# A change to a kernel

A Trainium2 kernel in raw Bass for eight cores. Each change is traced through the code before it is run; then its result is given, and at the end why.

## The inputs

From the reference program:

~~~python
kernel_name = 'mk_flamingo_gated_d1_seqx_r4_00dab9'
~~~

The reference program's inputs, by name, type and shape, before any split over the cores:

~~~text
x: float32 [4, 512, 512]
ctx_512: float32 [4, 512, 128]
g_xattn: float32 [1]
g_ffn: float32 [1]
L0_xattn_Wq: float32 [512, 512]
L0_xattn_Wkv_expand: float32 [1024, 128]
L0_xattn_Wout: float32 [512, 512]
L0_ffn_w_gating: float32 [2, 512, 2048]
L0_ffn_w_linear: float32 [2048, 512]
~~~

## The kernel

This version passes the check below. Parts that the changes do not touch are left out, as marked.

~~~python
from contextlib import ExitStack
import concourse.bass as bass
from concourse import mybir
F32 = mybir.dt.float32
F16 = mybir.dt.float16
BF16 = mybir.dt.bfloat16
FP8 = mybir.dt.float8e4
U16 = mybir.dt.uint16
I32 = mybir.dt.int32
ALU = mybir.AluOpType
ACT = mybir.ActivationFunctionType
AX = mybir.AxisListType
CORES = 8
P = 128
HEADS = 4
HD = P // HEADS
HALF = P // 2
ROWS = 3
EPS = 1e-5
MASKED = -1.0e30
DUMMY = 1.0e4
A_SCALE = 2.0**-8
BITS_MAGIC = 1.5 * 2.0**30
LEAST_BINADE = 1.5 * 2.0**-6
TO_THREE_BITS = 2.0**20
HIGHEST_BITS = 0x4040
def flamingo_core(nc, x, ctxT, key_weight, g_xattn, g_ffn, wqT, wkvT, woT, w_gating, w_linear, out):
    T, D = x.shape
    L, S = ctxT.shape
    F = w_linear.shape[0]
    TT, KT, KD, GROUPS, FT = T // P, S // P, D // P, D // P, F // P
    SCALE = float(HD) ** -0.5
    assert L == P and T == 256 and S == 2 * T and D == 512 and F == 2048
    MAX_UNITS = [(0, 1), (1, 0), (0, 0), (0, 2), (0, 3), (1, 2), (1, 1), (1, 3)]
    PAIR_SLOTS = [0, 1, 2, 0, 1, 2, 0, 1, 2, 0, 1, 2, 0, 1, 0, 1]
    HEAD_PAIRS = [(0, 1), (2, 3)]
    NEG_BATCHES = [(slice(0, 5), 4), (slice(5, 8), 7)]
    UNITS = [(0, (0, 1)), (0, (2, 3)), (1, (0, )), (1, (1, )), (1, (2, )), (1, (3, ))]
    KEY_COLUMNS = [[(1, HALF, slice(0, HALF)), (0, 0, slice(HALF, HALF + P))],
                   [(3, HALF, slice(0, HALF)), (2, 0, slice(HALF, HALF + P)), (1, 0, slice(HALF + P, HALF + 2 * P)),
                    (0, 0, slice(HALF + 2 * P, HALF + 3 * P))]]
    WIDTHS = [HALF + P, 3 * P + HALF]
    ADDED = (2, 3, 4)
    WIDTH = 1024
    SLICES, PARTS = F // WIDTH, 6
    CHUNKS = SLICES * PARTS
    CHUNK = 2 * WIDTH
    LANDED = [16 * (1 + (c % PARTS < 4)) for c in range(CHUNKS)]
    QUERIES = [(1, slice(0, P)), (0, slice(0, T)), (2, slice(0, T)), (3, slice(0, T)), (1, slice(P, T))]
    HALF_D = D // 2
    PIECE = CHUNK // 2
    PIECES = 2 * CHUNKS
    DVE_PIECES = (8, 9, 10, 11)
    ACT_PIECES = [n for n in range(PIECES) if n not in DVE_PIECES]
    WARM_UP, KEEP_WARM = 9, 8
    PAIRS = FT // 2
    SPLIT, LAST = 5, PAIRS - 1
    STEPS = ([(jp, tt, 1) for tt in range(TT) for jp in range(SPLIT)] + [(jp, 0, TT) for jp in range(SPLIT, LAST)]
             + [(LAST, tt, 1) for tt in range(TT)])
    OUT_PARTS = [(tt, c, c + D // 2) for tt in range(TT) for c in (0, D // 2)]
    OUTS = len(OUT_PARTS)
    SLICE_PAIRS = PAIRS // SLICES
    with ExitStack() as stack:
        def sb(name, shape, dt):
            return stack.enter_context(nc.sbuf_tensor(name, shape, dt))
        def sem(name):
            return stack.enter_context(nc.semaphore(name))
        wq = sb("wq", [P, KD, D], F32)
        wkv = sb("wkv", [P, 2 * D], F32)
        wk, wv = wkv[:, 0:D], wkv[:, D:2 * D]
        wo = sb("wo", [P, KD, D], F32)
        w_raw = sb("w_raw", [P, CHUNKS, CHUNK], F32)
        w_up = sb("w_up", [P, SLICES, 2, KD, WIDTH], FP8)
        w_down = sb("w_down", [P, FT, D], FP8)
        x_res = sb("x_res", [P, TT, D], F32)
        normed = sb("normed", [P, TT, D], F32)
        hT = sb("hT", [P, KD, T], F32)
        ctx = sb("ctx", [P, S], F32)
        kT = sb("kT", [P, GROUPS, S], F32)
# ... lines 80 to 87 left out
        attT = sb("attT", [P, GROUPS, T], F32)
        h2T = sb("h2T", [P, KD, T], FP8)
        ident = sb("ident", [P, P], F32)
        ident_bf = sb("ident_bf", [P, P], BF16)
# ... lines 92 to 109 left out
        out_tile = values[:, 0:TT, :]
        probs = [[probs0, wq[:, 0:3, :].rearrange("p k o -> p (k o)").rearrange("p (h n c) -> p h n c", h=HEADS, n=2)],
                 probs1]
        normed_8 = hT[:, 0, :].bitcast(FP8).rearrange("p (i d) -> p i d", i=TT)
        added = [hT[:, 2:4, :].rearrange("p k t -> p (k t)").rearrange("p (h t) -> p h t", h=HEADS),
                 normed[:, 0, :].rearrange("p (h t) -> p h t", h=HEADS)]
        inverse = normed[:, 1, :].rearrange("p (i t) -> p i t", i=2)
        seen_bits = ctx[:, :].bitcast(I32)
        binades = kT[:, 0:2, :].rearrange("p g s -> p (g s)").bitcast(BF16)
        quad_a = stack.enter_context(nc.psum_tensor("quad_a", [P, HEADS, 512], F32))
        quad_b = stack.enter_context(nc.psum_tensor("quad_b", [P, HEADS, 512], F32))
        ps_keys = [quad_a[:, g, :] for g in range(GROUPS)]
        ps_hT = [[quad_b[:, 0, 0:T], quad_b[:, 1, 0:T]], [quad_a[:, 0, 0:T], quad_a[:, 0, T:2 * T]]]
        ps_max = [quad_a[:, 0:2, :], quad_a[:, 2:4, :], quad_b[:, 0:2, :]]
        ps_small = quad_b[:, 2, :]
        ps_queries = [quad_b[:, b, :] for b in (3, 2, 2, 3, 3)]
        ps_values = [quad_b[:, b, :] for b in (3, 2, 2, 3)]
        ps_neg = [quad_b[:, 2, :], quad_a[:, 3, :]]
        ps_scores = quad_b
        ps_att = [quad_a[:, 0, :], quad_a[:, 1, :]]
        ps_out = [quad_a[:, 2, :], quad_a[:, 3, :]]
        ps_h2T = ps_out
        ps_y = ps_att
        ps_bits = quad_a[:, 2, 0:1]
        const_step, consts_ready = sem("const_step"), sem("consts_ready")
        small_in, small_ps, weights_ready, gates_ready, dummy_ready = (
            sem(n) for n in ("small_in", "small_ps", "weights_ready", "gates_ready", "dummy_ready"))
        x_in = [sem(f"x_in{i}") for i in range(TT)]
        ctx_in, wk_landed, wv_landed, wq_first, wo_landed = (
            sem(n) for n in ("ctx_in", "wk_landed", "wv_landed", "wq_first", "wo_landed"))
        wq_second = sem("wq_second")
        chunk_in = [sem(f"chunk_in{c}") for c in range(CHUNKS)]
        conv_dve, conv_act = sem("conv_dve"), sem("conv_act")
        ln1_stats, ln1_rstd, h1_ready = sem("ln1_stats"), sem("ln1_rstd"), sem("h1_ready")
        ln2_stats, ln2_rstd, h2_ready = sem("ln2_stats"), sem("ln2_rstd"), sem("h2_ready")
        hT_copied = sem("hT_copied")
        h1T_ps, hT_ready, h2T_ps, h2T_ready = (sem(n) for n in ("h1T_ps", "hT_ready", "h2T_ps", "h2T_ready"))
        k_ps, k_ready, q_ps, q_ready, v_ps, v_ready = (
            sem(n) for n in ("k_ps", "k_ready", "q_ps", "q_ready", "v_ps", "v_ready"))
        max_ps, max_ready, neg_step, neg_ps, neg_ready = (
            sem(n) for n in ("max_ps", "max_ready", "neg_step", "neg_ps", "neg_ready"))
        scores_ps, exp_ready, tri_ready, pv_done = (
            sem(n) for n in ("scores_ps", "exp_ready", "tri_ready", "pv_done"))
        add_step, added_ready = sem("add_step"), sem("added_ready")
        inverse_ready, att_ready = sem("inverse_ready"), sem("att_ready")
        proj_ps, x2_ready = sem("proj_ps"), sem("x2_ready")
        up_ps, gelu_ready, act_step, act_ready = (sem(n) for n in ("up_ps", "gelu_ready", "act_step", "act_ready"))
        y_ps, y_ready, out_ready, out_stored = sem("y_ps"), sem("y_ready"), sem("out_ready"), sem("out_stored")
        bits_joined, bits_folded, bits_ready, bits_ps, finite_known = (
            sem(n) for n in ("bits_joined", "bits_folded", "bits_ready", "bits_ps", "finite_known"))
        binade_step, piece_sum, pieces_rounded = sem("binade_step"), sem("piece_sum"), sem("pieces_rounded")
        general_gate_ps, general_ff1_ps, general_gelu, general_step, general_act = (
            sem(n) for n in ("general_gate_ps", "general_ff1_ps", "general_gelu", "general_step", "general_act"))
        general_y_ps, general_y, general_out, general_stored = (
            sem(n) for n in ("general_y_ps", "general_y", "general_out", "general_stored"))
        block = stack.enter_context(nc.Block())
        def chunk_home(c):
            m, part = c // PARTS, c % PARTS
            if part < 4:
                return w_up[:, m, part // 2, part % 2 * 2:part % 2 * 2 + 2, :].rearrange("p k f -> p (k f)")
            j = KD * (2 * m + part - 4)
            return w_down[:, j:j + KD, :].rearrange("p j d -> p (j d)")
        def piece_home(n):
            return chunk_home(n // 2)[:, PIECE * (n % 2):PIECE * (n % 2) + PIECE]
        def piece_raw(n):
            return w_raw[:, n // 2, PIECE * (n % 2):PIECE * (n % 2) + PIECE]
        def wait_converted(queue, first, end):
            act_done = [n for n in ACT_PIECES if first <= n < end]
            dve_done = [n for n in DVE_PIECES if first <= n < end]
            if act_done:
                queue.wait_ge(conv_act, ACT_PIECES.index(act_done[-1]) + 1)
            if dve_done:
                queue.wait_ge(conv_dve, DVE_PIECES.index(dve_done[-1]) + 1)
        def rounded_bf(c, width):
            return w_raw[:, c, :].bitcast(BF16)[:, 1::2].rearrange("p (a b) -> p a b", b=width)
        def unit_places(i):
            tt, groups = UNITS[i]
            return tt, groups, probs[tt][i % 2]
        def step_places(n):
            jp, tt, tiles = STEPS[n]
            t = slice(P * tt, P * (tt + tiles))
            if tiles == 1:
                bank = quad_b[:, 2 * (jp % 2) + tt if jp == LAST else n % 4, :]
                both = bank.rearrange("p (i j t) -> p i j t", i=2, j=2)
            else:
                first = 2 * (jp % 2)
                both = quad_b[:, first:first + 2, :].rearrange("p i (j t) -> p i j t", j=2)
            return both[:, 0], both[:, 1], gelu[n % 2][:, :, t], aT[:, 2 * jp:2 * jp + 2, t]
        def free_after(n):
            jp, tt, tiles = STEPS[n]
            if jp < SPLIT:
                return max(n - 3, 0)
            pair = jp - SPLIT
            return 2 * SPLIT - 2 + 2 * pair if pair < 2 else 2 * SPLIT + pair - 1
        def unless_finite(queue, general_path):
            queue.wait_ge(finite_known, 1)
            finite = queue.value_load(all_finite[0:1, 0:1], min_val=0, max_val=1)
            with queue.If(finite == 0):
                general_path()
        @block.sync
        def _(sp):
            def load_chunk(c):
                m, part = c // PARTS, c % PARTS
                if part < 4:
                    k = part % 2 * 2 * P
                    dst = w_raw[:, c, :].rearrange("p (k f) -> p k f", k=2)
                    for f in (0, WIDTH // 2):
                        src = w_gating[part // 2, k:k + 2 * P, WIDTH * m + f:WIDTH * m + f + WIDTH // 2]
                        sp.dma_start(dst[:, :, f:f + WIDTH // 2], src.rearrange("(k p) f -> p k f", p=P)
                                     ).then_inc(chunk_in[c], 16)
                else:
                    j = D * (2 * m + part - 4)
                    sp.dma_start(w_raw[:, c, :].rearrange("p (j d) -> p j d", d=D),
                                 w_linear[j:j + D, :].rearrange("(j p) d -> p j d", p=P)).then_inc(chunk_in[c], 16)
            sp.dma_start(ctx[:, :], ctxT).then_inc(ctx_in, 16)
            sp.dma_start(wk, wkvT[:, 0:D]).then_inc(wk_landed, 16)
            sp.dma_start(x_res[:, 0, :], x[0:P, :]).then_inc(x_in[0], 16)
            sp.dma_start(x_res[:, 1, :], x[P:2 * P, :]).then_inc(x_in[1], 16)
            sp.dma_start(small[:, 0:P], key_weight.rearrange("p o -> o p")).then_inc(small_in, 16)
            for i, g_in in enumerate((g_xattn, g_ffn)):
                sp.dma_start(small[:, P + i:P + i + 1], g_in.rearrange("(o a) -> o a", o=1)).then_inc(small_in, 16)
            sp.dma_start(wv, wkvT[:, D:2 * D]).then_inc(wv_landed, 16)
            sp.dma_start(wq[:, :, 0:HALF_D], wqT[:, 0:HALF_D].rearrange("(k p) o -> p k o", p=P)).then_inc(wq_first, 16)
            sp.dma_start(wq[:, :, HALF_D:D], wqT[:, HALF_D:D].rearrange("(k p) o -> p k o", p=P)).then_inc(wq_second, 16)
            for c in range(CHUNKS):
                if c == 5:
                    sp.dma_start(wo[:, :, :], woT.rearrange("(k p) o -> p k o", p=P)).then_inc(wo_landed, 16)
                load_chunk(c)
            for i, (tt, c0, c1) in enumerate(OUT_PARTS):
                sp.wait_ge(out_ready, i + 1)
                sp.dma_start(out[P * tt:P * tt + P, c0:c1], out_tile[:, tt, c0:c1]).then_inc(out_stored, 16)
            def general_path():
                for tt in range(TT):
                    sp.wait_ge(general_out, tt + 1)
                    sp.dma_start(out[P * tt:P * tt + P, :], out_tile[:, tt, :]).then_inc(general_stored, 16)
                sp.wait_ge(general_stored, 16 * TT)
            unless_finite(sp, general_path)
            sp.wait_ge(out_stored, 16 * OUTS)
        @block.tensor
        def _(pe):
            def transpose_tile(tt):
                for i, dst in enumerate(ps_hT[tt]):
                    for k in (2 * i, 2 * i + 1):
                        last = nc.tensor.transpose(dst[:, P * (k % 2):P * (k % 2) + P], normed[:, tt, P * k:P * k + P],
                                                   ident[:, :])
                    last.then_inc(h1T_ps, 1)
            def turn(tt):
                pe.wait_ge(h2_ready, tt + 1)
                for k in range(KD):
                    last = nc.tensor.matmul(ps_h2T[tt][:, P * k:P * k + P], normed_8[:, tt, P * k:P * k + P],
                                            ident_8[:, :], start=True, stop=True)
                last.then_inc(h2T_ps, 1)
            def by_head(bank, weights, moving, first, final):
                for h in range(HEADS):
                    last = nc.tensor.matmul(bank[HD * h:HD * h + HD, :], weights[:, h::HEADS], moving, start=first,
                                            stop=final, tile_position=(0, HD * h), skip_group_check=True)
                return last
            def spread_small():
                nc.tensor.matmul(ps_small[:, 0:1], small[:, 0:P], ones[0:1, 0:1], start=True, stop=True)
                nc.tensor.matmul(ps_small[:, 1:3], ones[0:1, :], small[:, P:P + 2], start=True, stop=True
                                 ).then_inc(small_ps, 1)
            def project_keys(g):
                by_head(ps_keys[g], wk[:, P * g:P * g + P], ctx[:, :], True, True).then_inc(k_ps, 1)
            def project_queries(i):
                g, t = QUERIES[i]
                for k in range(KD):
                    last = by_head(ps_queries[i][:, 0:t.stop - t.start], wq[:, k, P * g:P * g + P], hT[:, k, t], k == 0,
                                   k == KD - 1)
                last.then_inc(q_ps, 1)
            def project_values(kt):
                nc.tensor.matmul(ps_values[kt], ctx[:, P * kt:P * kt + P], wv[:, :], start=True, stop=True
                                 ).then_inc(v_ps, 1)
            def max_pair(i):
                tt, g = MAX_UNITS[i // 2]
                before = [j for j in range(i) if PAIR_SLOTS[j] == PAIR_SLOTS[i]]
                if before:
                    pe.wait_ge(max_ready, before[-1] + 1)
                for h in HEAD_PAIRS[i % 2]:
                    rows = slice(HD * h, HD * h + HD)
                    last = nc.tensor.matmul(ps_max[PAIR_SLOTS[i]][:, h % 2, 0:2 * P * (tt + 1)],
                                            qT[rows, g, P * tt:P * tt + P], kT[rows, g, 0:2 * P * (tt + 1)],
                                            start=True, stop=True)
                last.then_inc(max_ps, 1)
            def max_unit(u):
                max_pair(2 * u)
                max_pair(2 * u + 1)
            def transpose_negated(batch):
                pe.wait_ge(neg_step, 4 * (batch + 1))
                dst, tiles = ps_neg[batch].bitcast(BF16), NEG_BATCHES[batch][0]
                for i, tile in enumerate(range(tiles.start, tiles.stop)):
                    last = nc.tensor.transpose(dst[:, P * i:P * i + P], neg[:, tile, :, :].rearrange("p h r -> p (h r)"),
                                               ident_bf[:, :])
                last.then_inc(neg_ps, 1)
            def scores_unit(i):
                if i > 0:
                    pe.wait_ge(exp_ready, 2 * i)
                tt, groups, _ = unit_places(i)
                first = True
                for n, g in enumerate(groups):
                    for kt, q, columns in KEY_COLUMNS[tt]:
                        dst = slice(WIDTHS[tt] * n + columns.start, WIDTHS[tt] * n + columns.stop)
                        for h in range(HEADS):
                            rows = slice(HD * h, HD * h + HD)
                            nc.tensor.matmul(ps_scores[:, h, dst], kT[rows, g, P * kt:P * kt + P],
                                             qT[rows, g, P * tt + q:P * tt + P], start=first, stop=False,
                                             skip_group_check=True)
                        first = False
                tiles = slice(GROUPS * tt + groups[0], GROUPS * tt + groups[0] + len(groups))
                for is_all in (False, True):
                    for h in range(HEADS):
                        rows = slice(HD * h, HD * h + ROWS)
                        dst = ps_scores[:, h, 0:WIDTHS[tt] * len(groups)].rearrange("p (n c) -> p n c", n=len(groups))
                        moving = negT[rows, tiles, 0 if is_all else HALF:P]
                        if not is_all:
                            dst = dst[:, :, 0:HALF]
                        elif tt == 0:
                            dst = dst[:, :, HALF:HALF + P]
                        else:
                            dst = dst[:, 0, HALF:HALF + 3 * P].rearrange("p (k t) -> p k t", k=3)
                            moving = moving.broadcast_to([ROWS, 3, P])
                        last = nc.tensor.matmul(dst, ones_bf[rows, :], moving, start=False, stop=True,
                                                skip_group_check=True, tile_position=(HD * h, 0))
                last.then_inc(scores_ps, 1)
            def values_unit(i):
                pe.wait_ge(tri_ready, i + 1)
                tt, groups, weights = unit_places(i)
                bank = ps_att[i % 2]
                for n, g in enumerate(groups):
                    tiles = sorted(KEY_COLUMNS[tt])
                    for kt, q, columns in tiles:
                        for is_sum in (False, True):
                            if is_sum and i in ADDED:
                                continue
                            for h in range(HEADS):
                                c = P * g + HD * h
                                weight = ones[:, 0:HD] if is_sum else values[:, kt, c:c + HD]
                                dst = slice(T * is_sum + P * n + q, T * is_sum + P * n + P)
                                last = nc.tensor.matmul(bank[HD * h:HD * h + HD, dst], weight,
                                                        weights[:, h, n, columns],
                                                        start=(kt == 0 and not is_sum),
                                                        stop=(kt == tiles[-1][0]),
                                                        tile_position=(0, HD * h), skip_group_check=True)
                if i not in ADDED:
                    last.then_inc(pv_done, 1)
            def added_unit(i):
                pe.wait_ge(added_ready, ADDED.index(i) + 1)
                for h in range(HEADS):
                    last = nc.tensor.matmul(ps_att[i % 2][HD * h:HD * h + HD, T:T + P], ones[:, 0:HD],
                                            added[i % 2][:, h, :], start=False, stop=True,
                                            tile_position=(0, HD * h), skip_group_check=True)
                last.then_inc(pv_done, 1)
            def project_out(g, tt):
                last = nc.tensor.matmul(ps_out[tt], attT[:, g, P * tt:P * tt + P], wo[:, g, :], start=(g == 0),
                                        stop=(g == GROUPS - 1))
                if g == GROUPS - 1:
                    last.then_inc(proj_ps, 1)
            def up(n):
# ... lines 367 to 369 left out
                gates, factors, _, _ = step_places(n)
                for i, dst in enumerate((gates, factors)):
                    for jj in range(2):
                        m, f = jp // SLICE_PAIRS, P * ((2 * jp + jj) % (2 * SLICE_PAIRS))
                        for k in range(KD):
                            last = nc.tensor.matmul(dst[:, jj, :], w_up[:, m, i, k, f:f + P],
                                                    h2T[:, k, P * tt:P * (tt + tiles)],
                                                    start=(k == 0), stop=(k == KD - 1))
                last.then_inc(up_ps, 1)
            def down(n):
                jp, first, tiles = STEPS[n]
                pe.wait_ge(act_ready, n + 1)
                for tt in range(first, first + tiles):
                    for j in (2 * jp, 2 * jp + 1):
                        last = nc.tensor.matmul(ps_y[tt], aT[:, j, P * tt:P * tt + P], w_down[:, j, :],
                                                start=(j == 0), stop=(j == FT - 1))
                        if j == FT - 1:
                            last.then_inc(y_ps, 1)
            def keep_busy(bank, times):
                for _ in range(times):
                    nc.tensor.matmul(bank[:, 0:P], ones[:, :], ones[:, :], start=True, stop=True)
            pe.wait_ge(const_step, 3)
            keep_busy(quad_b[:, 3, :], WARM_UP)
            pe.wait_ge(ctx_in, 16)
            pe.wait_ge(wk_landed, 16)
            for g in range(GROUPS):
                project_keys(g)
# ... lines 397 to 403 left out
            transpose_tile(1)
            pe.wait_ge(wq_first, 16)
            pe.wait_ge(hT_ready, 1)
            pe.wait_ge(hT_copied, 1)
# ... lines 408 to 414 left out
            max_unit(0)
            pe.wait_ge(wv_landed, 16)
            project_values(0)
            pe.wait_ge(q_ready, 2)
# ... lines 419 to 423 left out
            project_queries(3)
            pe.wait_ge(q_ready, 3)
            max_unit(3)
            project_values(1)
            pe.wait_ge(q_ready, 4)
            max_unit(4)
            project_queries(4)
            max_unit(5)
            pe.wait_ge(v_ready, 2)
            project_values(2)
            pe.wait_ge(q_ready, 5)
            project_values(3)
            pe.wait_ge(v_ready, 3)
            transpose_negated(0)
            max_unit(6)
            pe.wait_ge(neg_ready, 1)
            pe.wait_ge(v_ready, KT)
            pe.wait_ge(max_ready, 12)
            scores_unit(0)
            max_unit(7)
            scores_unit(1)
            pe.wait_ge(max_ready, 15)
            values_unit(0)
            transpose_negated(1)
            scores_unit(2)
            values_unit(1)
            pe.wait_ge(neg_ready, 2)
            scores_unit(3)
            pe.wait_ge(wo_landed, 16)
            pe.wait_ge(att_ready, 1)
            project_out(0, 0)
            project_out(1, 0)
            values_unit(2)
            scores_unit(4)
            added_unit(2)
            pe.wait_ge(att_ready, 2)
            project_out(2, 0)
            project_out(3, 0)
            values_unit(3)
            scores_unit(5)
            added_unit(3)
            pe.wait_ge(att_ready, 3)
            project_out(0, 1)
            values_unit(4)
            pe.wait_ge(att_ready, 4)
            project_out(1, 1)
            added_unit(4)
            turn(0)
            values_unit(5)
            pe.wait_ge(exp_ready, 2 * len(UNITS))
            wait_converted(pe, 0, 8)
            pe.wait_ge(h2T_ready, 1)
            up(0)
            pe.wait_ge(att_ready, 5)
            project_out(2, 1)
            pe.wait_ge(att_ready, 6)
            project_out(3, 1)
# ... lines 481 to 485 left out
            down(1)
            wait_converted(pe, 2 * PARTS, 2 * PARTS + 8)
            up(4)
            wait_converted(pe, 10, 12)
# ... lines 490 to 494 left out
            up(6)
            wait_converted(pe, 2 * PARTS + 8, 2 * PARTS + 10)
            down(4)
            up(7)
# ... lines 499 to 509 left out
            down(10)
            wait_converted(pe, 2 * PARTS + 10, 2 * PARTS + 12)
            down(11)
            pe.wait_ge(bits_ready, 2)
# ... lines 514 to 516 left out
            def general_slice(m):
                if m == 0:
                    pe.wait_ge(y_ready, OUTS)
                pe.wait_ge(pieces_rounded, PARTS * (m + 1))
                for jp in range(SLICE_PAIRS * m, SLICE_PAIRS * (m + 1)):
                    first = 2 * (jp - SLICE_PAIRS * m)
                    if jp >= 2:
                        pe.wait_ge(general_step, jp - 1)
                    for i, done in ((0, general_gate_ps), (1, general_ff1_ps)):
                        for jj in range(2):
                            j = first + jj
                            for k in range(KD):
                                last = nc.tensor.matmul(quad_b[:, 2 * (jp % 2) + i, T * jj:T * jj + T],
                                                        rounded_bf(PARTS * m + 2 * i + k // 2, WIDTH)[
                                                            :, k % 2, P * j:P * j + P],
                                                        h2T[:, k, :], start=(k == 0), stop=(k == KD - 1))
                        last.then_inc(done, 1)
                    pe.wait_ge(general_act, jp + 1)
                    for jj in range(2):
                        j = 2 * jp + jj
                        for tt in range(TT):
                            last = nc.tensor.matmul(ps_y[tt], aT[:, j, P * tt:P * tt + P],
                                                    rounded_bf(PARTS * m + 4 + j // KD % 2, D)[:, j % KD, :],
                                                    start=(j == 0), stop=(j == FT - 1))
                if m == SLICES - 1:
# ... lines 542 to 548 left out
        def _(act):
            def copy(dst, src, done):
                nc.scalar.activation(dst, src, ACT.Copy).then_inc(done, 1)
            def keys_copy(g):
                act.wait_ge(k_ps, g + 1)
                copy(kT[:, g, :], ps_keys[g], k_ready)
            def queries_copy(i):
                act.wait_ge(q_ps, i + 1)
                g, t = QUERIES[i]
                copy(qT[:, g, t], ps_queries[i][:, 0:t.stop - t.start], q_ready)
            def values_copy(kt):
                act.wait_ge(v_ps, kt + 1)
                copy(values[:, kt, :], ps_values[kt], v_ready)
            def negated_copy(batch):
                act.wait_ge(neg_ps, batch + 1)
                tiles = NEG_BATCHES[batch][0]
                copy(negT[:, tiles, :].rearrange("p i t -> p (i t)"),
                     ps_neg[batch].bitcast(BF16)[:, 0:P * (tiles.stop - tiles.start)], neg_ready)
            def exp_unit(i):
                tt, groups, weights = unit_places(i)
                scores = ps_scores[:, :, 0:len(groups) * WIDTHS[tt]].rearrange("p h (n c) -> p h n c", n=len(groups))
                first = KEY_COLUMNS[tt][-1][2].start
                act.wait_ge(scores_ps, i + 1)
                if i >= 4:
                    act.wait_ge(pv_done, i - 1)
                nc.scalar.activation(weights[:, :, :, 0:first], scores[:, :, :, 0:first], ACT.Exp, scale=SCALE
                                     ).then_inc(exp_ready, 1)
                nc.scalar.activation(weights[:, :, :, first:WIDTHS[tt]], scores[:, :, :, first:WIDTHS[tt]], ACT.Exp,
                                     bias=dummy_bias[:, 0:1], scale=SCALE).then_inc(exp_ready, 1)
            def convert(n):
                act.wait_ge(chunk_in[n // 2], LANDED[n // 2])
                nc.scalar.activation(piece_home(n), piece_raw(n), ACT.Copy, saturate=False).then_inc(conv_act, 1)
            def second_layernorm(tt):
                act.wait_ge(h2T_ps, tt + 1)
                nc.scalar.activation(h2T[:, :, P * tt:P * tt + P], ps_h2T[tt].rearrange("p (k t) -> p k t", k=KD),
                                     ACT.Copy, saturate=False).then_inc(h2T_ready, 1)
            def gelu_step(n):
                gates, _, gelus, _ = step_places(n)
                act.wait_ge(up_ps, n + 1)
                if n >= 2:
                    act.wait_ge(act_step, n - 1)
                nc.scalar.activation(gelus, gates, ACT.Gelu_apprx_tanh).then_inc(gelu_ready, 1)
            for g in range(GROUPS):
                keys_copy(g)
            act.wait_ge(small_ps, 1)
            copy(weights0[:, :], ps_small[:, 0:1], weights_ready)
            nc.scalar.activation(gate[:, :], ps_small[:, 1:3], ACT.Tanh).then_inc(gates_ready, 1)
            act.wait_ge(h1T_ps, 2)
            copy(hT[:, 2:4, 0:P], ps_hT[0][1].rearrange("p (k t) -> p k t", k=2), hT_copied)
            act.wait_ge(h1T_ps, 4)
            copy(hT[:, :, P:2 * P], quad_a[:, 0, :].rearrange("p (k t) -> p k t", k=KD), hT_copied)
            queries_copy(0)
            queries_copy(1)
            values_copy(0)
            queries_copy(2)
            convert(0)
            queries_copy(3)
            convert(1)
            values_copy(1)
# ... lines 608 to 613 left out
            convert(4)
            act.wait_ge(dummy_ready, 1)
            exp_unit(0)
            convert(5)
# ... lines 618 to 628 left out
            exp_unit(5)
            act.wait_ge(gates_ready, 1)
            nc.scalar.activation(table_loader[:, :], gate[:, 0:1], ACT.Gelu_apprx_tanh)
            convert(16)
# ... lines 633 to 653 left out
            for tt, c0, c1 in OUT_PARTS:
                act.wait_ge(y_ps, tt + 1)
                nc.scalar.activation(y_bf[tt][:, c0:c1], ps_y[tt][:, c0:c1], ACT.Copy, scale=1.0 / A_SCALE
                                     ).then_inc(y_ready, 1)
            def general_path():
                for jp in range(PAIRS):
                    act.wait_ge(general_gate_ps, jp + 1)
                    if jp >= 2:
                        act.wait_ge(general_step, jp - 1)
                    nc.scalar.activation(gelu[jp % 2], quad_b[:, 2 * (jp % 2), :].rearrange("p (j t) -> p j t", j=2),
                                         ACT.Gelu_apprx_tanh).then_inc(general_gelu, 1)
                act.wait_ge(out_ready, OUTS)
                act.wait_ge(general_y_ps, 1)
                for tt in range(TT):
                    nc.scalar.activation(y_bf[tt], ps_y[tt], ACT.Copy, scale=1.0 / A_SCALE).then_inc(general_y, 1)
            unless_finite(act, general_path)
        @block.vector
        def _(dve):
            def statistics(tt, made):
                nc.vector.bn_stats(stats[:, tt, :], x_res[:, tt, :]).then_inc(made, 1)
                dve.wait_ge(made, 2 * tt + 1)
                nc.vector.bn_aggr(moments[:, tt, :], stats[:, tt, :]).then_inc(made, 1)
            def normal(tt, normal_tile, rstd_made, done):
                dve.wait_ge(rstd_made, 2 * tt + 2)
                nc.vector.tensor_scalar(normal_tile[:, tt, :], x_res[:, tt, :], moments[:, tt, 0:1],
                                        rstd[:, tt:tt + 1], ALU.subtract, ALU.mult, saturate=False).then_inc(done, 1)
# ... lines 680 to 692 left out
                maxima, rest = row_max[:, tiles, :], max_rest[:, tiles, :]
                parts = [neg[:, tiles, :, r] for r in range(ROWS)]
                dve.wait_ge(max_ready, 2 * (unit + 1))
                nc.vector.tensor_scalar(parts[0], maxima, -1.0, None, ALU.mult).then_inc(neg_step, 1)
                dve.wait_ge(neg_step, 4 * batch + 1)
                nc.vector.scalar_tensor_tensor(out=rest, in0=maxima, scalar=-1.0, in1=parts[0], op0=ALU.mult,
                                               op1=ALU.subtract).then_inc(neg_step, 1)
                dve.wait_ge(neg_step, 4 * batch + 2)
                nc.vector.tensor_copy(parts[1], rest).then_inc(neg_step, 1)
                dve.wait_ge(neg_step, 4 * batch + 3)
                nc.vector.tensor_tensor(parts[2], rest, parts[1], ALU.subtract).then_inc(neg_step, 1)
            def divide(i):
                tt, groups, _ = unit_places(i)
                bank, count, g = ps_att[i % 2], P * len(groups), groups[0]
                dve.wait_ge(pv_done, i + 1)
                nc.vector.reciprocal(inverse[:, i % 2, 0:count], bank[:, T:T + count]).then_inc(inverse_ready, 1)
                dve.wait_ge(inverse_ready, i + 1)
                nc.vector.tensor_tensor(attT[:, g:g + len(groups), P * tt:P * tt + P],
                                        bank[:, 0:count].rearrange("p (g t) -> p g t", t=P),
                                        inverse[:, i % 2, 0:count].rearrange("p (g t) -> p g t", t=P), ALU.mult
                                        ).then_inc(att_ready, 1)
            def residual(tt):
                dve.wait_ge(proj_ps, tt + 1)
                nc.vector.scalar_tensor_tensor(out=x_res[:, tt, :], in0=ps_out[tt], scalar=gate[:, 0:1],
                                               in1=x_res[:, tt, :], op0=ALU.mult, op1=ALU.add).then_inc(x2_ready, 1)
                dve.wait_ge(x2_ready, tt + 1)
                statistics(tt, ln2_stats)
            def convert(n):
                dve.wait_ge(chunk_in[n // 2], LANDED[n // 2])
                nc.vector.tensor_copy(piece_home(n), piece_raw(n), saturate=False).then_inc(conv_dve, 1)
            def join_bits(first, end):
                for c in range(first, end):
                    wait_converted(dve, 2 * c, 2 * c + 2)
                    if c == 0:
                        continue
                    if c >= 2:
                        dve.wait_ge(bits_joined, c - 1)
                    before = chunk_home(0).bitcast(I32) if c == 1 else seen_bits
                    nc.vector.tensor_tensor(seen_bits, before, chunk_home(c).bitcast(I32), ALU.bitwise_or
                                            ).then_inc(bits_joined, 1)
            def activations(n):
                _, factors, gelus, result = step_places(n)
                dve.wait_ge(gelu_ready, n + 1)
                nc.vector.scalar_tensor_tensor(out=result, in0=factors, scalar=A_SCALE, in1=gelus,
                                               op0=ALU.mult, op1=ALU.mult).then_inc(act_step, 1)
                dve.wait_ge(act_step, n + 1)
                bits = result.bitcast(U16)
                nc.vector.tensor_scalar(bits, bits, BITS_MAGIC, BITS_MAGIC, ALU.add, ALU.subtract
                                        ).then_inc(act_ready, 1)
            for tt in range(TT):
                dve.wait_ge(x_in[tt], 16)
                statistics(tt, ln1_stats)
            normal(0, normed, ln1_rstd, h1_ready)
            normal(1, normed, ln1_rstd, h1_ready)
            dve.wait_ge(h1T_ps, 1)
            nc.vector.tensor_copy(hT[:, 0:2, 0:P], ps_hT[0][0].rearrange("p (k t) -> p k t", k=2)).then_inc(hT_ready, 1)
            dve.wait_ge(consts_ready, 4)
            for u in range(5):
                max_unit(u)
            negated_max(0)
            max_unit(5)
            max_unit(6)
            max_unit(7)
            negated_max(1)
            divide(0)
            divide(1)
            convert(8)
            convert(9)
            divide(2)
            convert(10)
            dve.wait_ge(gates_ready, 1)
            residual(0)
            divide(3)
            normal(0, normed_8, ln2_rstd, h2_ready)
            convert(11)
            dve.wait_ge(v_ps, KT)
            join_bits(0, 6)
            divide(4)
            divide(5)
            activations(0)
            residual(1)
            activations(1)
            normal(1, normed_8, ln2_rstd, h2_ready)
            activations(2)
            activations(3)
            join_bits(6, 7)
            activations(4)
            join_bits(7, 8)
            activations(5)
            join_bits(8, 9)
            activations(6)
            join_bits(9, 10)
            activations(7)
            activations(8)
            join_bits(10, 11)
            activations(9)
            join_bits(11, 12)
            activations(10)
            dve.wait_ge(bits_joined, CHUNKS - 1)
            words = CHUNK // 4
            for i in range(3):
                words //= 2
                if i:
                    dve.wait_ge(bits_folded, i)
                nc.vector.tensor_tensor(seen_bits[:, 0:words], seen_bits[:, 0:words], seen_bits[:, words:2 * words],
                                        ALU.bitwise_or).then_inc(bits_folded, 1)
            dve.wait_ge(bits_folded, 3)
            folded = seen_bits[:, 0:words].bitcast(U16)
            nc.vector.tensor_scalar(folded, folded, HIGHEST_BITS, None, ALU.bitwise_and).then_inc(bits_ready, 1)
            dve.wait_ge(bits_ready, 1)
            nc.vector.tensor_reduce(most_bits[:, :], folded, axis=AX.X, op=ALU.max).then_inc(bits_ready, 1)
            activations(11)
            activations(12)
            activations(13)
            dve.wait_ge(bits_ps, 1)
            nc.vector.tensor_scalar(all_finite[:, :], ps_bits, 0.0, None, ALU.is_equal).then_inc(finite_known, 1)
            for i, (tt, c0, c1) in enumerate(OUT_PARTS):
                dve.wait_ge(y_ready, i + 1)
                nc.vector.scalar_tensor_tensor(out=out_tile[:, tt, c0:c1], in0=y_bf[tt][:, c0:c1], scalar=gate[:, 1:2],
                                               in1=x_res[:, tt, c0:c1], op0=ALU.mult, op1=ALU.add
                                               ).then_inc(out_ready, 1)
            def general_path():
                for m in range(SLICES):
                    for i in range(PARTS):
                        n = PARTS * m + i
                        raw, rounded = w_raw[:, n, :], w_raw[:, n, :].bitcast(BF16)[:, 1::2]
                        if n >= 1:
                            dve.wait_ge(pieces_rounded, n)
                        nc.vector.tensor_scalar(binades.bitcast(U16), raw.bitcast(U16)[:, 1::2],
                                                0x7F80, 0x40, ALU.bitwise_and, ALU.bitwise_or).then_inc(binade_step, 1)
                        dve.wait_ge(binade_step, 2 * n + 1)
                        nc.vector.tensor_scalar(binades, binades, LEAST_BINADE, TO_THREE_BITS, ALU.max, ALU.mult
                                                ).then_inc(binade_step, 1)
                        dve.wait_ge(binade_step, 2 * n + 2)
                        nc.vector.tensor_tensor(raw, raw, binades, ALU.add).then_inc(piece_sum, 1)
                        dve.wait_ge(piece_sum, n + 1)
                        nc.vector.tensor_tensor(rounded, raw, binades, ALU.subtract).then_inc(pieces_rounded, 1)
                    for jp in range(SLICE_PAIRS * m, SLICE_PAIRS * (m + 1)):
                        pair = aT[:, 2 * jp:2 * jp + 2, :]
                        dve.wait_ge(general_ff1_ps, jp + 1)
                        dve.wait_ge(general_gelu, jp + 1)
                        nc.vector.scalar_tensor_tensor(out=pair, in0=quad_b[:, 2 * (jp % 2) + 1, :].rearrange(
                            "p (j t) -> p j t", j=2), scalar=A_SCALE, in1=gelu[jp % 2], op0=ALU.mult, op1=ALU.mult
                            ).then_inc(general_step, 1)
                        dve.wait_ge(general_step, jp + 1)
                        bits = pair.bitcast(U16)
                        nc.vector.tensor_scalar(bits, bits, BITS_MAGIC, BITS_MAGIC, ALU.add, ALU.subtract
                                                ).then_inc(general_act, 1)
                dve.wait_ge(out_stored, 16 * OUTS)
                for tt in range(TT):
                    dve.wait_ge(general_y, tt + 1)
                    nc.vector.scalar_tensor_tensor(out=out_tile[:, tt, :], in0=y_bf[tt], scalar=gate[:, 1:2],
                                                   in1=x_res[:, tt, :], op0=ALU.mult, op1=ALU.add
                                                   ).then_inc(general_out, 1)
            unless_finite(dve, general_path)
        @block.gpsimd
        def _(pool):
            def inverse_deviation(stats_made, rstd_made, tt):
                one = rstd[:, tt:tt + 1]
                pool.wait_ge(stats_made, 2 * tt + 2)
                nc.gpsimd.tensor_scalar(one, moments[:, tt, 1:2], EPS, None, ALU.add).then_inc(rstd_made, 1)
                pool.wait_ge(rstd_made, 2 * tt + 1)
                nc.gpsimd.tensor_tensor(one, one, minus_half[:, :], ALU.pow).then_inc(rstd_made, 1)
            nc.gpsimd.memset(ones[:, :], 1.0).then_inc(const_step, 1)
            nc.gpsimd.memset(ident[:, :], 0.0).then_inc(const_step, 1)
            nc.gpsimd.memset(minus_half[:, :], -0.5).then_inc(const_step, 1)
            nc.gpsimd.memset(mask[:, :], 0.0).then_inc(const_step, 1)
            nc.gpsimd.memset(ones_bf[:, :], 1.0).then_inc(const_step, 1)
            nc.gpsimd.memset(neg[:, :, :, :], 0.0).then_inc(const_step, 1)
            pool.wait_ge(const_step, 6)
            nc.gpsimd.affine_select(out=ident[:, :], in_=ident[:, :], compare_op=ALU.not_equal, fill=1.0, base=0,
                                    pattern=[[-1, P]], channel_multiplier=1).then_inc(consts_ready, 1)
            nc.gpsimd.affine_select(out=mask[:, :], in_=mask[:, :], compare_op=ALU.is_ge, fill=MASKED, base=2 * P + 1,
                                    pattern=[[-1, KT * P]], channel_multiplier=2).then_inc(consts_ready, 1)
            pool.wait_ge(consts_ready, 1)
            nc.gpsimd.tensor_copy(ident_bf[:, :], ident[:, :]).then_inc(consts_ready, 1)
            nc.gpsimd.tensor_copy(ident_8[:, :], ident[:, :], saturate=False).then_inc(consts_ready, 1)
            for tt in range(TT):
                inverse_deviation(ln1_stats, ln1_rstd, tt)
            pool.wait_ge(weights_ready, 1)
            nc.gpsimd.tensor_scalar(dummy_bias[:, :], weights0[:, :], 1.0, DUMMY, ALU.subtract, ALU.mult
                                    ).then_inc(dummy_ready, 1)
            def cut_probabilities(i):
                tt, _, weights = unit_places(i)
                pool.wait_ge(exp_ready, 2 * (i + 1))
                tile = weights[:, :, :, 0:P].rearrange("p h n (k q) -> p (h n) k q", k=2)
                nc.gpsimd.affine_select(out=tile, in_=tile, compare_op=ALU.is_ge, fill=0.0, base=1,
                                        pattern=[[0, tile.shape[1]], [0, 2], [2, HALF]], channel_multiplier=-1
                                        ).then_inc(tri_ready, 1)
            def add_probabilities(i):
                weights, total = unit_places(i)[2], added[i % 2]
                last, third, second, first = (weights[:, :, 0, columns] for _, _, columns in KEY_COLUMNS[1])
                before = ADDED.index(i)
                pool.wait_ge(tri_ready, i + 1)
                if before >= 2:
                    pool.wait_ge(pv_done, i - 1)
                nc.gpsimd.tensor_tensor(total, first, second, ALU.add).then_inc(add_step, 1)
                pool.wait_ge(add_step, 2 * before + 1)
                nc.gpsimd.tensor_tensor(total, total, third, ALU.add).then_inc(add_step, 1)
                pool.wait_ge(add_step, 2 * before + 2)
                nc.gpsimd.tensor_tensor(total[:, :, HALF:P], total[:, :, HALF:P], last, ALU.add).then_inc(added_ready, 1)
            for i in range(5):
                cut_probabilities(i)
                if i in ADDED:
                    add_probabilities(i)
            inverse_deviation(ln2_stats, ln2_rstd, 0)
            cut_probabilities(5)
            inverse_deviation(ln2_stats, ln2_rstd, 1)
def kernel(x, ctx_512, g_xattn, g_ffn, L0_xattn_Wq, L0_xattn_Wkv_expand, L0_xattn_Wout, L0_ffn_w_gating,
# ... lines 902 to 905 left out
    def interleave(w):
        rows, cols = w.shape
        return w.reshape(rows, cols // P, HEADS, HD).transpose(0, 1, 3, 2).reshape(rows, cols)
    x, ctx = np.asarray(x), np.asarray(ctx_512)
    wkvT = np.asarray(L0_xattn_Wkv_expand).T
    half = wkvT.shape[1] // 2
    shared = {
# ... lines 913 to 915 left out
        "wkvT": np.concatenate([interleave(wkvT[:, :half]), wkvT[:, half:]], axis=1),
        "woT": np.asarray(L0_xattn_Wout).T,
        "w_gating": L0_ffn_w_gating,
        "w_linear": L0_ffn_w_linear,
    }
    shared = {name: np.ascontiguousarray(a) for name, a in shared.items()}
# ... lines 922 to 931 left out
    nc = bacc.Bacc("TRN2", target_bir_lowering=False, num_devices=1)
    order = ("x", "ctxT", "key_weight", "g_xattn", "g_ffn", "wqT", "wkvT", "woT", "w_gating", "w_linear")
    args = []
    for name in order:
        a = in_maps[0][f"in_{name}"]
        args.append(nc.dram_tensor(f"in_{name}", a.shape, mybir.dt.from_np(a.dtype), kind="ExternalInput").ap())
    out = nc.dram_tensor("out_tokens", in_maps[0]["in_x"].shape, F32, kind="ExternalOutput").ap()
    flamingo_core(nc, *args, out)
    r = run_bass_kernel_spmd(nc, in_maps, core_ids=list(range(CORES)))
    parts = [r.results[core]["out_tokens"] for core in range(CORES)]
    return np.stack([np.stack([parts[2 * b], parts[2 * b + 1]], axis=1).reshape(x.shape[1:])
                     for b in range(x.shape[0])])
~~~

## The check

Each version is built for the chip and then run in the instruction-level simulator with its race detector on. The run must end, and the outputs must be finite and agree with the reference within bounds. A version can fail by a data race, a semaphore race, a deadlock, NaN or inf, wrong values, a read of memory that it has not written, or a refusal by the build. The simulator fills memory that was never written with NaN and refuses most reads of bytes that still belong to an earlier tile.

## Change 1, to the kernel above

~~~diff
--- before.py
+++ after.py
@@ -45,7 +45,7 @@
     SLICES, PARTS = F // WIDTH, 6
     CHUNKS = SLICES * PARTS
     CHUNK = 2 * WIDTH
-    LANDED = [16 * (1 + (c % PARTS < 4)) for c in range(CHUNKS)]
+    LANES, OUT_PLACE = 4, 5
     QUERIES = [(1, slice(0, P)), (0, slice(0, T)), (2, slice(0, T)), (3, slice(0, T)), (1, slice(P, T))]
     HALF_D = D // 2
     PIECE = CHUNK // 2
@@ -135,10 +135,10 @@
         small_in, small_ps, weights_ready, gates_ready, dummy_ready = (
             sem(n) for n in ("small_in", "small_ps", "weights_ready", "gates_ready", "dummy_ready"))
         x_in = [sem(f"x_in{i}") for i in range(TT)]
-        ctx_in, wk_landed, wv_landed, wq_first, wo_landed = (
-            sem(n) for n in ("ctx_in", "wk_landed", "wv_landed", "wq_first", "wo_landed"))
+        ctx_in, wk_landed, wv_landed, wq_first = (
+            sem(n) for n in ("ctx_in", "wk_landed", "wv_landed", "wq_first"))
         wq_second = sem("wq_second")
-        chunk_in = [sem(f"chunk_in{c}") for c in range(CHUNKS)]
+        lane = [sem(f"lane{i}") for i in range(LANES)]
         conv_dve, conv_act = sem("conv_dve"), sem("conv_act")
         ln1_stats, ln1_rstd, h1_ready = sem("ln1_stats"), sem("ln1_rstd"), sem("h1_ready")
         ln2_stats, ln2_rstd, h2_ready = sem("ln2_stats"), sem("ln2_rstd"), sem("h2_ready")
@@ -173,6 +173,11 @@
             return chunk_home(n // 2)[:, PIECE * (n % 2):PIECE * (n % 2) + PIECE]
         def piece_raw(n):
             return w_raw[:, n // 2, PIECE * (n % 2):PIECE * (n % 2) + PIECE]
+        def place(c):
+            return c + (c >= OUT_PLACE)
+        def wait_landed(queue, n):
+            for i in (n % 2 * 2, n % 2 * 2 + 1):
+                queue.wait_ge(lane[i], 16 * (place(n // 2) + 1))
         def wait_converted(queue, first, end):
             act_done = [n for n in ACT_PIECES if first <= n < end]
             dve_done = [n for n in DVE_PIECES if first <= n < end]
@@ -208,19 +213,21 @@
                 general_path()
         @block.sync
         def _(sp):
-            def load_chunk(c):
+            def load_chunk(c, i):
                 m, part = c // PARTS, c % PARTS
+                if place(c) > 0:
+                    sp.wait_ge(lane[i], 16 * place(c))
                 if part < 4:
-                    k = part % 2 * 2 * P
-                    dst = w_raw[:, c, :].rearrange("p (k f) -> p k f", k=2)
-                    for f in (0, WIDTH // 2):
-                        src = w_gating[part // 2, k:k + 2 * P, WIDTH * m + f:WIDTH * m + f + WIDTH // 2]
-                        sp.dma_start(dst[:, :, f:f + WIDTH // 2], src.rearrange("(k p) f -> p k f", p=P)
-                                     ).then_inc(chunk_in[c], 16)
+                    k, f = part % 2 * 2 + i // 2, i % 2 * (WIDTH // 2)
+                    sp.dma_start(w_raw[:, c, WIDTH // 2 * i:WIDTH // 2 * (i + 1)],
+                                 w_gating[part // 2, P * k:P * k + P, WIDTH * m + f:WIDTH * m + f + WIDTH // 2]
+                                 ).then_inc(lane[i], 16)
                 else:
-                    j = D * (2 * m + part - 4)
-                    sp.dma_start(w_raw[:, c, :].rearrange("p (j d) -> p j d", d=D),
-                                 w_linear[j:j + D, :].rearrange("(j p) d -> p j d", p=P)).then_inc(chunk_in[c], 16)
+                    j = D * (2 * m + part - 4) + P * i
+                    sp.dma_start(w_raw[:, c, D * i:D * i + D], w_linear[j:j + P, :]).then_inc(lane[i], 16)
+            def load_out(i):
+                sp.wait_ge(lane[i], 16 * OUT_PLACE)
+                sp.dma_start(wo[:, i, :], woT[P * i:P * i + P, :]).then_inc(lane[i], 16)
             sp.dma_start(ctx[:, :], ctxT).then_inc(ctx_in, 16)
             sp.dma_start(wk, wkvT[:, 0:D]).then_inc(wk_landed, 16)
             sp.dma_start(x_res[:, 0, :], x[0:P, :]).then_inc(x_in[0], 16)
@@ -232,9 +239,11 @@
             sp.dma_start(wq[:, :, 0:HALF_D], wqT[:, 0:HALF_D].rearrange("(k p) o -> p k o", p=P)).then_inc(wq_first, 16)
             sp.dma_start(wq[:, :, HALF_D:D], wqT[:, HALF_D:D].rearrange("(k p) o -> p k o", p=P)).then_inc(wq_second, 16)
             for c in range(CHUNKS):
-                if c == 5:
-                    sp.dma_start(wo[:, :, :], woT.rearrange("(k p) o -> p k o", p=P)).then_inc(wo_landed, 16)
-                load_chunk(c)
+                if c == OUT_PLACE:
+                    for i in range(LANES):
+                        load_out(i)
+                for i in range(LANES):
+                    load_chunk(c, i)
             for i, (tt, c0, c1) in enumerate(OUT_PARTS):
                 sp.wait_ge(out_ready, i + 1)
                 sp.dma_start(out[P * tt:P * tt + P, c0:c1], out_tile[:, tt, c0:c1]).then_inc(out_stored, 16)
@@ -449,7 +458,8 @@
             values_unit(1)
             pe.wait_ge(neg_ready, 2)
             scores_unit(3)
-            pe.wait_ge(wo_landed, 16)
+            for i in range(LANES):
+                pe.wait_ge(lane[i], 16 * (OUT_PLACE + 1))
             pe.wait_ge(att_ready, 1)
             project_out(0, 0)
             project_out(1, 0)
@@ -576,7 +586,7 @@
                 nc.scalar.activation(weights[:, :, :, first:WIDTHS[tt]], scores[:, :, :, first:WIDTHS[tt]], ACT.Exp,
                                      bias=dummy_bias[:, 0:1], scale=SCALE).then_inc(exp_ready, 1)
             def convert(n):
-                act.wait_ge(chunk_in[n // 2], LANDED[n // 2])
+                wait_landed(act, n)
                 nc.scalar.activation(piece_home(n), piece_raw(n), ACT.Copy, saturate=False).then_inc(conv_act, 1)
             def second_layernorm(tt):
                 act.wait_ge(h2T_ps, tt + 1)
@@ -718,7 +728,7 @@
                 dve.wait_ge(x2_ready, tt + 1)
                 statistics(tt, ln2_stats)
             def convert(n):
-                dve.wait_ge(chunk_in[n // 2], LANDED[n // 2])
+                wait_landed(dve, n)
                 nc.vector.tensor_copy(piece_home(n), piece_raw(n), saturate=False).then_inc(conv_dve, 1)
             def join_bits(first, end):
                 for c in range(first, end):
@@ -766,7 +776,7 @@
             normal(0, normed_8, ln2_rstd, h2_ready)
             convert(11)
             dve.wait_ge(v_ps, KT)
-            join_bits(0, 6)
+            join_bits(0, 2)
             divide(4)
             divide(5)
             activations(0)
@@ -774,15 +784,17 @@
             activations(1)
             normal(1, normed_8, ln2_rstd, h2_ready)
             activations(2)
+            join_bits(2, 3)
             activations(3)
-            join_bits(6, 7)
+            join_bits(3, 5)
             activations(4)
-            join_bits(7, 8)
+            join_bits(5, 6)
             activations(5)
+            join_bits(6, 8)
+            activations(6)
             join_bits(8, 9)
-            activations(6)
+            activations(7)
             join_bits(9, 10)
-            activations(7)
             activations(8)
             join_bits(10, 11)
             activations(9)
~~~

### Trace

1. Hunks in order.
   - Constants: `LANDED` goes; `LANES, OUT_PLACE = 4, 5` comes.
   - Semaphores: `wo_landed` and the twelve `chunk_in` go; four `lane` semaphores come.
   - Helpers: `place(c)` and `wait_landed(queue, n)`.
   - Sync queue: `load_chunk(c, i)` and `load_out(i)` cut each chunk of `w_raw`, and `wo`, into four DMAs, each behind a wait on its own lane.
   - Main load loop: `wo` at place 5, then four lanes for each chunk.
   - Tensor queue: the wait before `project_out(0, 0)` becomes four lane waits.
   - Both `convert` functions use `wait_landed`.
   - Vector queue: `join_bits(0, 6)` is split, and later joins move behind later `activations`. Touched: `seen_bits` (on `ctx`), `w_up`, `w_down`, `bits_joined`.

2. Lane counting. `place` gives 0..4 for c = 0..4 and 6..12 for c = 5..11; place 5 belongs to `wo`.
   - c = 0 skips its wait and brings each lane to 16.
   - c = 1 waits for 16 and brings it to 32.
   - c = 4 waits for 64 and brings it to 80.
   - `load_out` waits for `16 * OUT_PLACE` = 80 and brings it to 96.
   - c = 5 has place 6, waits for 96, and brings it to 112.
   - c = 11 has place 12, waits for 192, and brings it to 208.
   
   No place is missing and no wait asks for more than its predecessors give.

3. Can two DMAs in flight mix their increments on one lane? The Trainium skill's page "DMA: Bandwidth & Descriptors" warns that with two in flight on one semaphore a threshold can pass before the earlier one has fully landed. Here `sp.wait_ge(lane[i], 16 * place(c))` holds the issue of DMA number place(c) until all earlier ones on that lane have completed. At most one transfer per lane is outstanding. A consumer wait at 16·(p+1) can be met only once transfer p is complete; later increments only raise the value. `load_out` has the same guard. All waits at 80, 96 and 112 are sound, whether the consumer arrives early or late.

4. Addresses for gate chunks. The previous destination was `"p (k f) -> p k f"` with k = 2, so element offset is 1024·k + f. The new destination is `w_raw[:, c, 512 i : 512 (i+1)]`.
   - i = 0: row block `part % 2 * 2`, f = 0.
   - i = 1: same block, f = 512.
   - i = 2: next block, f = 0.
   - i = 3: next block, f = 512.
   
   Offsets 0, 512, 1024 and 1536 match. With c = 7, m = 1, part = 1, i = 3: k = 3, source rows 384..511, columns 1536..2047 of `w_gating[0]`, offset 1536. The earlier form took rows 256..511 with the second block at 1024 and f = 512: the same bytes. Both sides are [128, 512] fp32 with no cast, which the SP queue may carry.

5. Addresses for `w_linear`. c = 11, m = 1, part = 5: base 512·3 = 1536. Lane 3 reads rows 1920..2047 into columns 1536..2047. The last row is 2047, inside F = 2048. c = 4 gives base 0. The old `(j p) d -> p j d` placed block j at 512·j, which equals `D * i`. For `wo`, `wo[:, i, :]` takes rows 128i..128i+127, as the old `(k p) o` did. Nothing overlaps and nothing is left unwritten.

6. Does `wait_landed` cover the piece read? A piece is 1024 columns. n even reads columns 0..1023 of its chunk and waits on lanes 0 and 1, which write 0..511 and 512..1023. n odd waits on 2 and 3, which write 1024..2047. The threshold is 16·(place(n // 2)+1).
   - n = 0 waits for 16.
   - n = 8 and 9 (c = 4) wait for 80.
   - n = 10 and 11 (c = 5) wait for 112.
   - n = 23 waits for 208.
   
   Each is exactly the value after that chunk's own DMA. The same thresholds serve both the scalar and vector engines.

7. Does the tensor engine see all of `wo`? It waits on all four lanes for `16 * (OUT_PLACE + 1)` = 96, after which each quarter has landed. `project_out` reads `wo[:, g, :]` for all g only later on this queue.

8. Can the sync queue lock up? Its lane waits depend only on its own earlier DMAs, whose sources are inputs and whose destinations (`w_raw`, `wo`) need no release by a printed consumer. Stores follow after the last load. No lane wait depends on compute, so no cycle forms there; the load simply proceeds in steps.

9. Vector order of joins. New sequence: join 0–1, divides 4 and 5, activations 0, residual 1, activations 1, normal 1, activations 2, join 2, activations 3, joins 3–4, activations 4, join 5, activations 5, joins 6–7, activations 6, join 8, activations 7, join 9, activations 8, join 10, activations 9, join 11. Every c from 0 to 11 occurs once. c = 1 starts with `chunk_home(0)`; c = 2 waits `bits_joined` ≥ 1; c = 8 waits 7; c = 11 waits 10. The final wait for `CHUNKS - 1` = 11 matches eleven increments. Each c still waits on its own two pieces before reading them: c = 4 needs `conv_dve` ≥ 2, c = 5 needs 4, both from converts already issued.

10. Could a moved join deadlock against the scalar queue? Each join now stands at its old position or later among the `activations`. Its `conv_act` wait is therefore no earlier than one that already had to be reachable. Moving it later delays only `bits_joined`, which is consumed by the vector queue after activations(10). No printed tensor or scalar wait uses `bits_joined`, and `bits_ready` comes after it either way.

11. What ordering went with the early joins 2–5? Before `divide(4)` and `activations(0)` the vector queue used to wait for `conv_act` ≥ 8; now it waits for ≥ 4. Does a write behind it need the lost half? `divide(4)` writes `inverse` and `attT` behind `pv_done` ≥ 5; converts read `w_raw` and write `w_up`, so they share no bytes with it. `activations(0)` waits `gelu_ready` ≥ 1. The table load for gelu and `convert(16)` stand after `exp_unit(5)`, and `convert(16)` is entry 12 of `ACT_PIECES`, so entries 0..7 precede it on the strict-FIFO scalar queue. The homes of `aT` and `gelu` are in the omitted lines; the gelu wait still orders the first write of `aT` behind those converts.

12. `seen_bits` overwrites `ctx`. Its first write, at c = 1, remains behind `dve.wait_ge(v_ps, KT)`; the later ones are on the same engine with `bits_joined` waits. The join operands live in `w_up` and `w_down`, which no printed later instruction overwrites. The delayed reads therefore see the same bits.

13. The general path rewrites `w_raw`. By then joins through c = 11 have waited for every convert, and each convert waited for both of its lanes. The four quarter DMAs of each chunk are thus complete before the vector engine writes there. `general_slice` is partly left out and its printed lines use no changed name.

14. Weighing. The riskiest new access is a `convert` reading a piece fed by two of four reused lane semaphores. It is closed by `sp.wait_ge(lane[i], 16 * place(c))` together with the threshold `16 * (place(n // 2) + 1)`. The next risk is the thinner wait before `activations(0)`, closed by `gelu_ready`. No fault was reached on the printed lines, so the forecast is a pass; the small residue is in unseen lines that might lean on the old join position.

Verdict before the run: it passes the check (chance of passing: 91 in 100).

### Result

The version passed the check. It also gave the right result on a Trainium2 chip.

## Why change 1 passed

A near version failed with a semaphore race:

~~~text
SemaphoreRace: SP (I-67) waits for semaphore $115 chunk_in0 >= 16, which can be met by SP (I-62) (incremented it to 16) and also by SP (I-65) (incremented it to 64): on hardware the wait may pass after either.
~~~

From that version to this one:

~~~diff
--- before.py
+++ after.py
@@ -46,6 +46,5 @@
     CHUNKS = SLICES * PARTS
     CHUNK = 2 * WIDTH
-    TRANSFERS = 4
-    LANDED = [16 * TRANSFERS] * CHUNKS
+    LANES, OUT_PLACE = 4, 5
     QUERIES = [(1, slice(0, P)), (0, slice(0, T)), (2, slice(0, T)), (3, slice(0, T)), (1, slice(P, T))]
     HALF_D = D // 2
@@ -137,8 +136,8 @@
             sem(n) for n in ("small_in", "small_ps", "weights_ready", "gates_ready", "dummy_ready"))
         x_in = [sem(f"x_in{i}") for i in range(TT)]
-        ctx_in, wk_landed, wv_landed, wq_first, wo_landed = (
-            sem(n) for n in ("ctx_in", "wk_landed", "wv_landed", "wq_first", "wo_landed"))
+        ctx_in, wk_landed, wv_landed, wq_first = (
+            sem(n) for n in ("ctx_in", "wk_landed", "wv_landed", "wq_first"))
         wq_second = sem("wq_second")
-        chunk_in = [sem(f"chunk_in{c}") for c in range(CHUNKS)]
+        lane = [sem(f"lane{i}") for i in range(LANES)]
         conv_dve, conv_act = sem("conv_dve"), sem("conv_act")
         ln1_stats, ln1_rstd, h1_ready = sem("ln1_stats"), sem("ln1_rstd"), sem("h1_ready")
@@ -175,4 +174,9 @@
         def piece_raw(n):
             return w_raw[:, n // 2, PIECE * (n % 2):PIECE * (n % 2) + PIECE]
+        def place(c):
+            return c + (c >= OUT_PLACE)
+        def wait_landed(queue, n):
+            for i in (n % 2 * 2, n % 2 * 2 + 1):
+                queue.wait_ge(lane[i], 16 * (place(n // 2) + 1))
         def wait_converted(queue, first, end):
             act_done = [n for n in ACT_PIECES if first <= n < end]
@@ -210,14 +214,19 @@
         @block.sync
         def _(sp):
-            def transfer(c, i):
+            def load_chunk(c, i):
                 m, part = c // PARTS, c % PARTS
+                if place(c) > 0:
+                    sp.wait_ge(lane[i], 16 * place(c))
                 if part < 4:
                     k, f = part % 2 * 2 + i // 2, i % 2 * (WIDTH // 2)
                     sp.dma_start(w_raw[:, c, WIDTH // 2 * i:WIDTH // 2 * (i + 1)],
                                  w_gating[part // 2, P * k:P * k + P, WIDTH * m + f:WIDTH * m + f + WIDTH // 2]
-                                 ).then_inc(chunk_in[c], 16)
+                                 ).then_inc(lane[i], 16)
                 else:
                     j = D * (2 * m + part - 4) + P * i
-                    sp.dma_start(w_raw[:, c, D * i:D * i + D], w_linear[j:j + P, :]).then_inc(chunk_in[c], 16)
+                    sp.dma_start(w_raw[:, c, D * i:D * i + D], w_linear[j:j + P, :]).then_inc(lane[i], 16)
+            def load_out(i):
+                sp.wait_ge(lane[i], 16 * OUT_PLACE)
+                sp.dma_start(wo[:, i, :], woT[P * i:P * i + P, :]).then_inc(lane[i], 16)
             sp.dma_start(ctx[:, :], ctxT).then_inc(ctx_in, 16)
             sp.dma_start(wk, wkvT[:, 0:D]).then_inc(wk_landed, 16)
@@ -231,14 +240,9 @@
             sp.dma_start(wq[:, :, HALF_D:D], wqT[:, HALF_D:D].rearrange("(k p) o -> p k o", p=P)).then_inc(wq_second, 16)
             for c in range(CHUNKS):
-                if c == 5:
-                    for k in range(KD):
-                        sp.wait_ge(chunk_in[4], 16 * (k + 1))
-                        sp.dma_start(wo[:, k, :], woT[P * k:P * k + P, :]).then_inc(wo_landed, 16)
-                for i in range(TRANSFERS):
-                    if c == 5:
-                        sp.wait_ge(wo_landed, 16 * (i + 1))
-                    elif c > 0:
-                        sp.wait_ge(chunk_in[c - 1], 16 * (i + 1))
-                    transfer(c, i)
+                if c == OUT_PLACE:
+                    for i in range(LANES):
+                        load_out(i)
+                for i in range(LANES):
+                    load_chunk(c, i)
             for i, (tt, c0, c1) in enumerate(OUT_PARTS):
                 sp.wait_ge(out_ready, i + 1)
@@ -455,5 +459,6 @@
             pe.wait_ge(neg_ready, 2)
             scores_unit(3)
-            pe.wait_ge(wo_landed, 16 * KD)
+            for i in range(LANES):
+                pe.wait_ge(lane[i], 16 * (OUT_PLACE + 1))
             pe.wait_ge(att_ready, 1)
             project_out(0, 0)
@@ -582,5 +587,5 @@
                                      bias=dummy_bias[:, 0:1], scale=SCALE).then_inc(exp_ready, 1)
             def convert(n):
-                act.wait_ge(chunk_in[n // 2], LANDED[n // 2])
+                wait_landed(act, n)
                 nc.scalar.activation(piece_home(n), piece_raw(n), ACT.Copy, saturate=False).then_inc(conv_act, 1)
             def second_layernorm(tt):
@@ -724,5 +729,5 @@
                 statistics(tt, ln2_stats)
             def convert(n):
-                dve.wait_ge(chunk_in[n // 2], LANDED[n // 2])
+                wait_landed(dve, n)
                 nc.vector.tensor_copy(piece_home(n), piece_raw(n), saturate=False).then_inc(conv_dve, 1)
             def join_bits(first, end):
~~~

The change most easily breaks where one lane semaphore counts thirteen DMAs in turn. A DMA adds its 16 in parts, from engines that finish independently, so the skill's DMA page warns that two in flight on one semaphore can pass a threshold early. `sp.wait_ge(lane[i], 16 * place(c))`, and `16 * OUT_PLACE` for `wo`, allow only one outstanding transfer per lane. Reaching `16 * (place(n // 2) + 1)` therefore means exactly that quarter and all earlier ones have landed.

The near version issued the four transfers of chunk 0 with no wait between them, all on `chunk_in[0]`. Then `sp.wait_ge(chunk_in[c - 1], 16 * (i + 1))` asked for 16 at c = 1. The message says that wait can be met by I-62, at 16, or I-65, at 64: any of the four may supply the count, so it names no particular transfer. Here each quarter has its own semaphore. The full waits for 64 were not the reported fault.

The rule comes from the message and the DMA page. The shifted joins still wait on their own pieces, and `bits_joined` still reaches 11.

The trace in hindsight. Step 3 decided it: one outstanding transfer per lane, so each multiple of 16 has one meaning. Step 1 is false in "each behind a wait on its own lane": the four transfers of c = 0 have none, since `place(0)` is 0; step 2 states this correctly. The counts of steps 2 to 6 and 9 hold on recount: 208 at the end of each lane, and eleven `bits_joined` increments.

Step 11 rests partly on left-out lines: the converts of pieces 6 and 7, the first gelu step, and the homes of `aT` and `gelu`. The pass of simulator and chip settles the doubt of step 14 that unseen lines might lean on the old join position, for the inputs run. The general path may not have been exercised.

To carry over. When several DMAs share a semaphore and a wait asks for less than their total, check that each DMA that the wait does not count is issued only after that wait or after the full count of the DMAs that it counts, and that every consumer threshold names exactly its transfer's place.
